# A change to a kernel

A Trainium2 kernel in raw Bass. Each change is traced through the code before it is run; then its result is given, and at the end why.

## The inputs

From the reference program:

~~~python
kernel_name = 'mk_vit_tower_postln_d4_tok_img1024_r4_d58ed1'
~~~

The reference program's inputs, by name, type and shape:

~~~text
x: float32 [32, 3, 96, 96]
L0_tok_W_lin: float32 [256, 768]
L0_tok_b_lin: float32 [256]
L0_tok_class_token: float32 [1, 1, 256]
L0_tok_position_embeddings: float32 [1, 37, 256]
L0_attn_w_attn: float32 [256, 768]
L0_attn_b_attn: float32 [768]
L0_attn_w_proj: float32 [256, 256]
L0_attn_b_proj: float32 [256]
L0_ffn_w1: float32 [1024, 256]
L0_ffn_b1: float32 [1024]
L0_ffn_w2: float32 [256, 1024]
L0_ffn_b2: float32 [256]
L1_attn_Wq: float32 [256, 512]
L1_attn_Wk: float32 [256, 512]
L1_attn_Wv: float32 [256, 512]
L1_attn_Wa: float32 [256, 512]
L1_attn_ba: float32 [512]
L1_attn_Wo: float32 [512, 256]
L1_attn_gamma: float32 [256]
L1_attn_beta: float32 [256]
L1_ffn_w1: float32 [256, 1024]
L1_ffn_b1: float32 [1024]
L1_ffn_w2: float32 [1024, 256]
L1_ffn_b2: float32 [256]
L2_attn_W_qkv: float32 [768, 256]
L2_attn_b_qkv: float32 [768]
L2_attn_W_o: float32 [256, 256]
L2_attn_b_o: float32 [256]
L2_ffn_router_kernel_DE: float32 [256, 8]
L2_ffn_kernel_gating_EDF: float32 [8, 256, 512]
L2_ffn_kernel_up_EDF: float32 [8, 256, 512]
L2_ffn_kernel_down_EFD: float32 [8, 512, 256]
L3_attn_w_down_q: float32 [128, 256]
L3_attn_w_down_kv: float32 [128, 256]
L3_attn_w_up_q: float32 [1024, 128]
L3_attn_w_up_k: float32 [1024, 128]
L3_attn_w_up_v: float32 [1024, 128]
L3_attn_w_out: float32 [256, 1024]
L3_attn_ln_scale: float32 [256]
L3_attn_ln_bias: float32 [256]
L3_ffn_clip_x: float32 [1]
L3_ffn_clip_down: float32 [1]
L3_ffn_w_gate: float32 [704, 256]
L3_ffn_w_up: float32 [704, 256]
L3_ffn_w_down: float32 [256, 704]
~~~

## The kernel

This version passes the check below. Parts that the changes do not touch are left out, as marked.

~~~python
import concourse.bass as bass
from concourse import mybir
from contextlib import ExitStack
F32 = mybir.dt.float32
F32R = mybir.dt.float32r
BF16 = mybir.dt.bfloat16
I32 = mybir.dt.int32
U32 = mybir.dt.uint32
ALU = mybir.AluOpType
ACT = mybir.ActivationFunctionType
AX = mybir.AxisListType
B, T, D = 32, 37, 256
PER = 3
R = PER * T
NT = -(-B // PER)
KD = D // 128
# ... lines 17 to 31 left out
def after(eng, sem, n):
    if not isinstance(n, int) or n > 0:
        eng.wait_ge(sem, n)
# ... lines 35 to 47 left out
class Core:
    def __init__(self, nc, dram):
        self.nc, self.dram = nc, dram
        sb = nc.alloc_sbuf_tensor
# ... lines 52 to 60 left out
        self.psum = nc.alloc_psum_tensor("psum", [128, 8, 512], F32)
        self.loaded = {}
    def bank(self, n):
        return self.psum[:, n, :]
    def weights(self, stage, parts):
        at, views, loads = [0, 0], {}, []
        for name, rows, n, small in parts:
# ... lines 68 to 91 left out
def load_next(sp, loads, sem):
    for dst, src in loads:
        sp.dma_start(dst, src).then_inc(sem, 16)
# ... lines 95 to 100 left out
def cols(ap, n, w):
    return ap.rearrange("p (n w) -> p n w", n=n, w=w)
# ... lines 103 to 105 left out
        mm = core.nc.tensor.matmul(out, left[a], right[b], start=first and n == 0, stop=last and n == len(passes) - 1)
    return mm
def embed(core, weights, tables, mine, next_loads, next_sem):
    nc, X = core.nc, core.X
    nf = 6
    RING = 4
    with ExitStack() as stack:
        st = Stage(core, stack, "embed")
        sb = lambda n, s, d=F32: stack.enter_context(nc.sbuf_tensor(n, s, d))
# ... lines 115 to 122 left out
        with nc.Block() as block:
            @block.sync
            def _(sp):
                for n, c in enumerate(THIRDS):
                    sp.dma_start(wl[:, c], wl_dram[:, c]).then_inc(w_in[n], 16)
                for t in range(NT):
                    after(sp, low, t - RING + 1)
                    sp.dma_start(ring[:, t % RING], core.dram["patches"][t]).then_inc(patches_in[t % RING], 16)
# ... lines 131 to 133 left out
            def _(pool):
# ... lines 135 to 137 left out
                load_next(pool, next_loads, next_sem)
            @block.scalar
            def _(act):
                for t in range(NT):
                    if t == 0:
                        for n, c in enumerate(THIRDS):
                            act.wait_ge(w_in[n], 16)
                            nc.scalar.activation(wp[0][:, c], wl[:, c], ACT.Copy).then_inc(w_high, 1)
                    act.wait_ge(patches_in[t % RING], 16 * (t // RING + 1))
                    after(act, y_ps, t - 1)
                    nc.scalar.activation(xp[0][:, t % 2], ring[:, t % RING], ACT.Copy).then_inc(high, 1)
# ... lines 149 to 183 left out
IMGS = 6
UNITS = [(u, list(range(2 * u, min(2 * u + 2, NT))), list(range(IMGS * u, min(IMGS * u + IMGS, B)))) for u in range(-(-B // IMGS))]
NU = len(UNITS)
NP = B // 2
PR = 64 + T
# ... lines 189 to 191 left out
def v_phases(units, phase=1):
    return len([1 for u, f in V_PHASES if u < units - 1 or (u == units - 1 and f <= phase)])
def pairs_of(units):
    return min(3 * units, NP)
def head_of(cq, e):
    return 8 * (cq % 2) + 2 * (cq // 2) + e
def pair_attention(core, name, w, mine, next_loads, next_sem, scale, prep=None, route=None):
    nc, X = core.nc, core.X
    NC2 = 2 * R
    S0, PTB, OB, M1, M2 = 0, 4, 5, 6, 7
# ... lines 202 to 204 left out
    with ExitStack() as stack:
        st = Stage(core, stack, name)
        sb = lambda n, s, d=F32: stack.enter_context(nc.sbuf_tensor(f"{name}_{n}", s, d))
        xT = sb("xT", [128, 2, KD, NC2])
# ... lines 209 to 222 left out
        (xT_ps, xT_done, q_ps, q_done, k_ps, k_done, v_ps, v_done, s_ps, shifted, exp_done, pt_ps, pt_done, o_ps, o_done,
         oT_ps, oT_done, y_ps, z_done, var_ready, norm_done, xb_done, zeroed, set_up) = st.sems(
# ... lines 225 to 236 left out
        def width(u):
            return len(UNITS[u][2]) * T
        def at(img):
            return (img % IMGS) * T
        with nc.Block() as block:
            @block.sync
            def _(sp):
                load_next(sp, next_loads, next_sem)
                if route:
                    sp.wait_ge(blank_set, 1)
                    sp.dma_start(core.dram["expert_sums"][SUMS:SUMS + B * T, :].rearrange("(p n) d -> p n d", p=2 * T),
                                 blank[:2 * T].unsqueeze(1).broadcast_to([2 * T, B // 2, D])).then_inc(blank_out, 16)
                    for u in range(NU - 1):
                        sp.wait_ge(norm_done, u + 1)
                        for table, sem in (("expert_rows", route.rows_out), ("expert_sums", route.sums_out)):
                            by_row = core.dram[table][2 * u * R:2 * (u + 1) * R, :].rearrange("(t p) d -> p t d", p=R)
                            for rows in (slice(0, 96), slice(96, R)):
                                sp.dma_start(by_row[rows], X[rows, 2 * u:2 * (u + 1), :]).then_inc(sem, 16)
                    sp.wait_ge(blank_out, 16)
# ... lines 256 to 293 left out
            def _(act):
                act.wait_ge(mine[0], mine[1])
                def x_T(u):
                    act.wait_ge(xT_ps, u + 1)
                    after(act, v_ps, v_phases(u - 1))
                    tiles = UNITS[u][1]
                    if len(tiles) == 2:
                        nc.scalar.activation(xT[:, u % 2].rearrange("p c (t r) -> p c t r", t=2),
                                             core.bank(M1)[:, 0:4 * R].rearrange("p (t c r) -> p c t r", t=2, c=KD), ACT.Copy).then_inc(xT_done, 1)
                    else:
                        nc.scalar.activation(xT[:, u % 2, :, 0:2 * T], cols(core.bank(M1)[:, 0:KD * R], KD, R)[:, :, T:R], ACT.Copy).then_inc(xT_done, 1)
# ... lines 305 to 320 left out
                def exps(s):
                    act.wait_ge(shifted, s + 1)
                    nc.scalar.activation(P[:PR, s % 2, :, 0:T], P[:PR, s % 2, :, 0:T], ACT.Exp, scale=scale).then_inc(exp_done, 1)
                def p_T(s, half):
                    act.wait_ge(pt_ps, 2 * s + half + 1)
                    after(act, o_ps, s - 1)
                    nc.scalar.activation(PT[:PR, s % 2, 4 * half:4 * half + 4].rearrange("p n (b q) -> p n b q", b=2),
                                         cols(core.bank(PTB)[:PR, 0:512], 4, 128).rearrange("p n (b q) -> p n b q", b=2)[:, :, :, 0:T], ACT.Copy).then_inc(pt_done, 1)
# ... lines 329 to 337 left out
                for s in range(STEPS):
# ... lines 339 to 353 left out
                    if route and s == NP:
                        for b in range(ROUTED // 2):
                            act.wait_ge(rt_ps, b + 1)
                            bank = core.bank(M1 if b == 3 else S0 + b)
                            nc.scalar.activation(route.XT[:, :, 2 * b * R:2 * (b + 1) * R].rearrange("p c (t r) -> p c t r", t=2),
                                                 bank[:, 0:2 * KD * R].rearrange("p (t c r) -> p c t r", t=2, c=KD), ACT.Copy).then_inc(rt_done, 1)
                    if prep and 12 <= s < 16:
                        i, part = (s - 12) // 2, prep.quarters[s - 12]
                        act.wait_ge(p_scales, 1)
                        nc.scalar.activation(part, part, ACT.Copy, bias=ROUND, scale=prep.inv[:, i:i + 1]).then_inc(p_scaled, 1)
            @block.vector
            def _(dve):
# ... lines 366 to 369 left out
                nc.vector.tensor_copy(mask[:PR], w["pair_mask"].unsqueeze(1).broadcast_to([PR, 4, T])).then_inc(set_up, 1)
                nc.vector.memset(core.bank(OB)[:PR, 0:272], 1.0).then_inc(set_up, 1)
                def shift(s):
                    dve.wait_ge(s_ps, s + 1)
# ... lines 374 to 377 left out
                    nc.vector.tensor_tensor(P[:PR, s % 2].rearrange("p (j h) k -> p j h k", j=4)[:, :, :, 0:T], scores,
                                            peaks.unsqueeze(3).broadcast_to([PR, 4, 4, T]), ALU.subtract).then_inc(shifted, 1)
                def normalise(s):
# ... lines 381 to 386 left out
                    nc.vector.tensor_tensor(O[:PR, s % 2].rearrange("p c (e d) -> p c e d", e=2),
                                            o[:, :, 0:32].rearrange("p c (e d) -> p c e d", e=2),
                                            r.unsqueeze(3).broadcast_to([PR, 8, 2, 16]), ALU.mult).then_inc(o_done, 1)
                def v_out(u, phase):
# ... lines 391 to 394 left out
                    for e in range(2):
                        rows = slice(64 * e, 64 * e + T)
# ... lines 397 to 400 left out
                def residual(u):
# ... lines 402 to 405 left out
                    nc.vector.tensor_tensor(z[:R, p, 0:n], cols(core.bank(M2)[:R, 0:n * D], n, D), xb[:R, p, 0:n], ALU.add).then_inc(z_done, 1)
# ... lines 407 to 415 left out
                for s in range(STEPS):
# ... lines 417 to 429 left out
                    if prep and s == 3:
                        dve.wait_ge(next_sem, 16 * len(next_loads))
# ... lines 432 to 447 left out
            def _(pe):
                pe.wait_ge(mine[0], mine[1])
                def x_T(u):
# ... lines 451 to 455 left out
                    mm.then_inc(xT_ps, 1)
# ... lines 457 to 463 left out
                def q_project(u):
                    pe.wait_ge(xT_done, u + 1)
                    after(pe, v_done, v_phases(u))
                    project(u, core.bank(M2), 0, q_ps)
                def k_project(u):
                    pe.wait_ge(xT_done, u + 1)
# ... lines 470 to 483 left out
                def score(s):
# ... lines 485 to 491 left out
                    for c in range(2):
                        for b in range(2):
                            a = at(2 * s + b)
                            for j in range(4):
                                rows = slice(32 * j, 32 * j + 32)
# ... lines 497 to 499 left out
                    mm.then_inc(s_ps, 1)
                def p_T(s, half):
                    pe.wait_ge(exp_done, s + 1)
# ... lines 503 to 528 left out
                def o_project(u):
                    pe.wait_ge(oT_done, pairs_of(u + 1))
                    pe.wait_ge(q_done, min(u + 3, NU))
# ... lines 532 to 538 left out
                def routed_T():
                    pe.wait_ge(shifted, NP)
                    pe.wait_ge(v_done, v_phases(NU, 0))
# ... lines 542 to 549 left out
                def routed_logits(first, last):
                    pe.wait_ge(rt_done, last // 2)
                    pe.wait_ge(next_sem, 16 * len(next_loads))
# ... lines 553 to 560 left out
                for s in range(STEPS):
# ... lines 562 to 568 left out
                    if 1 <= s <= NP:
                        p_T(s - 1, 0)
                    if u + 1 < NU:
# ... lines 572 to 579 left out
                    if 1 <= s <= NP:
                        p_T(s - 1, 1)
                    if u + 1 < NU and s % 3 == 0:
# ... lines 583 to 585 left out
                    if u + 1 < NU and s % 3 == 2 and images_of(u + 1, 1):
                        v_project(u + 1, 1)
                    if 1 <= s <= NP:
                        values(s - 1)
                    if route and s == NP:
# ... lines 591 to 593 left out
                o_project(NU - 1)
        st.clear()
def latent_attention(core, w, mine, next_loads, next_sem, scale, prep, lead):
    nc, X = core.nc, core.X
    NC2 = 2 * R
    S0, PTB, UB, M1, M2, M3 = 0, 2, 3, 5, 6, 7
    NQK, RING = 8, 12
    FIRST_BANKS = (0, 1, 3, 4)
    with ExitStack() as stack:
        st = Stage(core, stack, "L3")
        sb = lambda n, s, d=F32: stack.enter_context(nc.sbuf_tensor(f"L3_{n}", s, d))
        xin = lead.xin
        xT = sb("xT", [128, 2, KD, NC2])
# ... lines 607 to 613 stand in the diff
        mx, rc = sb("mx", [128, 2, 16]), sb("rc", [128, 2, 16])
        OT = sb("OT", [128, 8, RING * T])
# ... lines 616 to 624 stand in the diff
        wuq, wuk, wuv = w["L3_wuq"], w["L3_wuk"], w["L3_wuv"]
        wo = cols(w["L3_wo"], 8, D)
# ... lines 627 to 632 stand in the diff
            return slice(img % IMGS * T, (img % IMGS + 1) * T)
        TILE_AT = {4: 0, 5: 1, 7: 2, 8: 3, 10: 4, 11: 5, 13: 6, 14: 7, 15: 8, 16: 9}
        def projected(s):
            return sum(at <= s for at in TILE_AT)
        def pairs_for(t):
            return min((PER * t + PER - 1) // 2, NP - 1) + 1
        def turns(s):
            u, k = unit_of(s), s % 3
            return [(u + 1, n) for n in ((0, 1, 2), (3, 4, 5), (6, 7))[k]] if u + 1 < NU else []
# ... lines 642 to 648 stand in the diff
                    n = len(UNITS[u][1])
                    after(pool, xT_ps, u)
                    pool.wait_ge(pvar, u)
                    nc.gpsimd.tensor_tensor(prs[:R, 0:n], pmv[:R, 0:n, 1], core.eps[:R].broadcast_to([R, n]), ALU.add)
                    pool.drain()
                    nc.gpsimd.tensor_tensor(prs[:R, 0:n], prs[:R, 0:n], core.nhalf[:R, 0:n], ALU.pow)
                    pool.drain()
                    for m, t in enumerate(UNITS[u][1]):
                        last = nc.gpsimd.tensor_scalar(xin[:R, m], X[:R, t, :], pmv[:R, m, 0:1], prs[:R, m:m + 1], ALU.subtract, ALU.mult)
                    last.then_inc(x_staged, 1)
                def combine(u, n):
                    i, e = NQK * u + n, slice(0, width(u))
                    pool.wait_ge(turned, i + 1)
                    after(pool, s_ps, pairs_of(u - 1))
                    dst, a, b = (qT if n < 4 else kT)[:, u % 2, n % 4], by_cos[:, i % 2], by_sin[:, i % 2]
                    nc.gpsimd.tensor_tensor(dst[:, 0, e], a[:, 0, e], b[:, 1, e], ALU.subtract)
                    nc.gpsimd.tensor_tensor(dst[:, 1, e], a[:, 1, e], b[:, 0, e], ALU.add).then_inc(rotated, 1)
                def normalise(s):
                    pool.wait_ge(sum_ready, s + 1)
                    nc.gpsimd.tensor_tensor(P[:PR, s % 2, :, 0:T], P[:PR, s % 2, :, 0:T], rc[:PR, s % 2].unsqueeze(2).broadcast_to([PR, 16, T]),
                                            ALU.mult).then_inc(p_ready, 1)
                def norm(u):
                    p, n = u % 2, len(UNITS[u][1])
# ... lines 672 to 676 left out
                    for m, t in enumerate(UNITS[u][1]):
# ... lines 678 to 684 left out
                for s in range(NP + 1):
                    u, k = unit_of(s), s % 3
# ... lines 687 to 689 left out
                    if s < NP:
# ... lines 691 to 693 left out
                    if k == 0 and u + 2 < NU:
# ... lines 695 to 697 left out
                norm(NU - 2)
                norm(NU - 1)
            @block.scalar
            def _(act):
                act.wait_ge(mine[0], mine[1])
# ... lines 703 to 709 stand in the diff
                        dst = xT[:, u % 2, c, 0:width(u)]
                        if n == 2:
                            a, d = src[:, :, c, :], dst.rearrange("p (t r) -> p t r", t=2)
                        else:
                            a, d = src[:, 0, c, T:R], dst
                        last = nc.scalar.activation(d, a, ACT.Identity, bias=w["L3_bias"][:, c:c + 1], scale=w["L3_scale"][:, c:c + 1])
                    last.then_inc(xT_done, 1)
# ... lines 717 to 726 stand in the diff
                    nc.scalar.activation(U[:, half], core.psum[:, UB:UB + 2, 0:8 * T], ACT.Copy).then_inc(u_done, 1)
                def exps(s):
                    act.wait_ge(shifted, s + 1)
                    nc.scalar.activation(P[:PR, s % 2, :, 0:T], P[:PR, s % 2, :, 0:T], ACT.Exp, scale=scale).then_inc(exp_done, 1)
                def p_T(s, half):
                    act.wait_ge(pt_ps, 2 * s + half + 1)
                    after(act, u_ps, 2 * (s - 1))
                    nc.scalar.activation(PT[:PR, s % 2, 4 * half:4 * half + 4].rearrange("p n (b q) -> p n b q", b=2),
                                         cols(core.bank(PTB)[:PR, 0:512], 4, 128).rearrange("p n (b q) -> p n b q", b=2)[:, :, :, 0:T], ACT.Copy).then_inc(pt_done, 1)
                def o_T(s, half):
                    at = 2 * s % RING * T
                    act.wait_ge(o_ps, 2 * s + half + 1)
                    after(act, y_ps, (2 * s + 1 - RING) // PER + 1)
                    nc.scalar.activation(OT[:, 4 * half:4 * half + 4, at:at + 2 * T], cols(core.bank(M3)[:, 0:8 * T], 4, 2 * T), ACT.Copy).then_inc(oT_done, 1)
                x_T(0)
# ... lines 742 to 749 stand in the diff
                        p_T(s - 1, 0)
                    if s < NP:
                        exps(s)
                    if k == 2 and u + 2 < NU:
                        x_T(u + 2)
                    if s >= 1:
                        p_T(s - 1, 1)
                    if k == 2 and u + 2 < NU:
                        c_out(u + 2)
                    if s >= 1:
# ... lines 760 to 767 stand in the diff
                        act.wait_ge(p_scales, 1)
                        for part, i in prep.thirds(s - 8):
                            last = nc.scalar.activation(part, part, ACT.Copy, bias=ROUND, scale=prep.inv[:, i:i + 1])
                        last.then_inc(p_scaled, 1)
            @block.vector
            def _(dve):
                def input_stats(u):
                    after(dve, x_staged, u - 1)
                    for m, t in enumerate(UNITS[u][1]):
                        nc.vector.bn_stats(pstat[:R, m], X[:R, t, :])
                    dve.drain()
                    for m in range(len(UNITS[u][1])):
                        last = nc.vector.bn_aggr(pmv[:R, m], pstat[:R, m])
                    last.then_inc(pvar, 1)
                def turn(u, n):
                    i, k = NQK * u + n, len(UNITS[u][2])
                    bank = core.bank(M1 if u else FIRST_BANKS[n % 4])
                    src = cols(bank[:, 0:2 * NC2], 2, NC2)[:, :, 0:k * T].rearrange("p h (i t) -> p h i t", i=k)
                    dve.wait_ge(qk_ps, i + 1)
                    after(dve, rotated, i - 1)
# ... lines 788 to 790 left out
                    last.then_inc(turned, 1)
                def shift(s):
                    dve.wait_ge(s_ps, s + 1)
                    peaks = mx[:PR, s % 2].rearrange("p (j h) -> p j h", j=2)
# ... lines 795 to 797 left out
                    nc.vector.tensor_tensor(P[:PR, s % 2].rearrange("p (j h) k -> p j h k", j=2)[:, :, :, 0:T], scores,
                                            peaks.unsqueeze(3).broadcast_to([PR, 2, 8, T]), ALU.subtract).then_inc(shifted, 1)
                def sums(s):
                    dve.wait_ge(exp_done, s + 1)
                    after(dve, p_ready, s - 1)
                    nc.vector.tensor_reduce(rc[:PR, s % 2], P[:PR, s % 2, :, 0:T], AX.X, ALU.add)
                    dve.drain()
                    nc.vector.reciprocal(rc[:PR, s % 2], rc[:PR, s % 2]).then_inc(sum_ready, 1)
                def residual(t):
# ... lines 807 to 810 left out
                    nc.vector.scalar_tensor_tensor(z[:R, p, m], X[:R, t, :], 2.0, core.bank(M2)[:R, 0:D], ALU.mult, ALU.add).then_inc(z_done, 1)
# ... lines 812 to 824 left out
                for s in range(NP + 1):
# ... lines 826 to 839 left out
                    if k == 2 and u + 3 < NU:
                        input_stats(u + 3)
                    if s == 5:
                        dve.wait_ge(next_sem, 16 * len(next_loads))
# ... lines 844 to 855 left out
                    if s >= NP - 1:
# ... lines 857 to 866 left out
            def _(pe):
                pe.wait_ge(mine[0], mine[1])
                def x_T(u):
                    after(pe, x_staged, u)
                    after(pe, xT_done, min(u, 1))
                    after(pe, oT_done, 2 * (3 * (u - 2) + 1))
                    for m, t in enumerate(UNITS[u][1]):
                        for c in range(KD):
                            mm = nc.tensor.transpose(core.bank(M3)[:, (m * KD + c) * R:(m * KD + c + 1) * R], xin[:R, m, c * 128:(c + 1) * 128],
                                                     core.ident[:R, :R])
                    mm.then_inc(xT_ps, 1)
# ... lines 878 to 884 stand in the diff
                                                  start=kd == 0, stop=kd == KD - 1)
                    mm.then_inc(c_ps, 1)
                def up(u, n):
                    i, g = NQK * u + n, n % 4
                    pe.wait_ge(c_done, u + 1)
                    after(pe, turned, i if u else i - 3)
                    bank = core.bank(M1 if u else FIRST_BANKS[n % 4])
                    wu = wuq if n < 4 else wuk
                    for h in range(2):
# ... lines 894 to 911 stand in the diff
                    pe.wait_ge(rotated, NQK * (u + 1))
                    after(pe, shifted, s)
                    if rows2:
                        pe.wait_ge(half_ps, s + 1)
                    for g in range(4):
                        for b in range(2):
                            for h in range(2):
                                for j in range(2):
                                    rows = slice(64 * rows2 + 32 * j, 64 * rows2 + 32 * j + 32)
                                    at = (4 * rows2 + g) * T
                                    mm = nc.tensor.matmul(core.bank(S0 + j)[64 * b:64 * b + T, at:at + T],
                                                          qT[rows, u % 2, g, h, own(2 * s + b)], kT[rows, u % 2, g, h, own(2 * s + b)],
                                                          start=h == 0, stop=h == 1)
                    mm.then_inc(s_ps if rows2 else half_ps, 1)
                def p_T(s, half):
                    pe.wait_ge(p_ready, s + 1)
                    after(pe, pt_done, 2 * s + half)
                    for i in range(4):
                        cq = 4 * half + i
                        mm = nc.tensor.transpose(core.bank(PTB)[:PR, 128 * i:128 * i + PR],
                                                 P[:PR, s % 2, 2 * cq:2 * cq + 2].rearrange("p e k -> p (e k)")[:, 0:PR], core.ident[:PR, :PR])
# ... lines 933 to 944 stand in the diff
                    pe.wait_ge(u_done, 2 * s + half + 1)
                    after(pe, oT_done, 2 * s + half)
                    for i in range(4):
                        for e in range(2):
                            head = 2 * (4 * half + i) + e
                            mm = nc.tensor.matmul(core.bank(M3)[64 * e:64 * e + 64, 2 * i * T:2 * (i + 1) * T], wuv[:, 64 * head:64 * (head + 1)],
                                                  U[:, half, e, 2 * i * T:2 * (i + 1) * T], start=True, stop=True)
                    mm.then_inc(o_ps, 1)
# ... lines 953 to 959 stand in the diff
                    first = min(PER * t, B - PER) % RING * T
                    for c in range(8):
                        mm = nc.tensor.matmul(core.bank(M2)[:R, 0:D], OT[:, c, first:first + R], wo[:, c, :], start=c == 0, stop=c == 7)
                    mm.then_inc(y_ps, 1)
                def weights_T(i):
                    s, b, used = prep.ROUNDS[i]
                    pe.wait_ge(p_quantised, 3)
                    if used is None:
                        pe.wait_ge(turned, NQK * NU)
                    elif used < 0:
                        pe.wait_ge(shifted, NP)
                    else:
                        pe.wait_ge(pT_done, used + 1)
                    for dst, src in prep.pieces(i, core.bank(b)):
                        rows = src.shape[0]
                        mm = nc.tensor.transpose(dst, src, core.identb[:rows, :rows])
                    mm.then_inc(pT_ps, 1)
                x_T(0)
                latents(0)
                for n in range(NQK):
                    up(0, n)
# ... lines 981 to 988 stand in the diff
                    u, k = unit_of(s), s % 3
                    todo = turns(s)
                    if s < NP:
                        score(s, 0)
                        score(s, 1)
                    if s == NP:
# ... lines 995 to 1000 left out
                    if k == 2 and u + 2 < NU:
# ... lines 1002 to 1004 left out
                    if s in TILE_AT and k == 1 and s < NP:
# ... lines 1006 to 1009 left out
                    if k == 2 and u + 2 < NU:
# ... lines 1011 to 1013 left out
                    if s in TILE_AT and (k != 1 or s == NP):
# ... lines 1015 to 1017 left out
                    if s >= 1:
                        gather(s - 1, 1)
                    if s == NP:
                        weights_T(3)
                    if s >= 1:
# ... lines 1023 to 1030 stand in the diff
                        up(*late[1])
                    if s == NP - 1:
                        weights_T(0)
                o_project(NT - 1, NP)
        st.clear()
def decay_attention(core, w, mine, next_loads, next_sem):
    nc, X = core.nc, core.X
    nh, hd, DI = 8, 64, 512
    with ExitStack() as stack:
        st = Stage(core, stack, "L1a")
        sb = lambda n, s, d=F32: stack.enter_context(nc.sbuf_tensor(f"L1a_{n}", s, d))
        xin = sb("xin", [128, 2, D])
        xT = [sb("xT_high", [128, 2, KD, R], F32R), sb("xT_low", [128, 2, KD, R], F32R)]
# ... lines 1044 to 1062 left out
        (pvar, x_staged, xT_ps, xT_high, xT_low, q_ps, q_done, k_ps, k_done, n2_ready, rn_ready, v_ps, v_done, a_ps, a_clamped,
         la_high, la_low, e_ps, e_done, qT_ps, qs_done, kT_ps, kT_done, ks_done, s_ps, s_done, oT_ps, oT_done,
         y_ps, z_done, var_ready, rstd_ready, norm_done, set_up, w_high, w_low, mask_turn, rstd_of_first, x_first) = st.sems(
            "pvar x_staged xT_ps xT_high xT_low q_ps q_done k_ps k_done n2_ready rn_ready v_ps v_done a_ps a_clamped "
            "la_high la_low e_ps e_done qT_ps qs_done kT_ps kT_done ks_done s_ps s_done oT_ps oT_done "
            "y_ps z_done var_ready rstd_ready norm_done set_up w_high w_low mask_turn rstd_of_first x_first")
        wo = cols(w["L1_wo"], 4, D)
        with nc.Block() as block:
            @block.sync
            def _(sp):
                load_next(sp, next_loads, next_sem)
            @block.gpsimd
            def _(pool):
# ... lines 1076 to 1079 left out
                def body(i, p):
                    if isinstance(i, int) and i == 0:
                        pool.wait_ge(pvar, 1)
                        rstd_on_pool(core, prs[:R, 0], pmv[:R, 0, 1:2]).then_inc(rstd_of_first, 1)
                    elif live(i, 0):
                        after(pool, xT_ps, i - 1)
                        pool.wait_ge(pvar, i + 1)
# ... lines 1087 to 1094 left out
                        nc.gpsimd.tensor_tensor(xin[:R, p], xin[:R, p], w["L1_beta"], ALU.add).then_inc(x_staged, 1)
# ... lines 1096 to 1106 left out
            def _(act):
                act.wait_ge(mine[0], mine[1])
                for n, c in enumerate("akqv"):
                    nc.scalar.activation(W[0][:, n], cols(w[f"L1_w{c}"], KD, DI), ACT.Copy).then_inc(w_high, 1)
                def body(i, p):
# ... lines 1112 to 1122 left out
                    if F:
                        act.wait_ge(xT_ps, f + 1)
                        after(act, a_ps, f - 1)
                        nc.scalar.activation(xT[0][:, pf], cols(core.bank(5)[:, 0:KD * R], KD, R), ACT.Copy).then_inc(xT_high, 1)
# ... lines 1127 to 1129 left out
                    if O:
                        act.wait_ge(oT_ps, t + 1)
                        after(act, y_ps, t - 1)
                        nc.scalar.activation(OT[:, pt], cols(core.bank(4)[:, 0:4 * R], 4, R), ACT.Copy).then_inc(oT_done, 1)
                    if G:
                        act.wait_ge(kT_ps, g + 1)
                        after(act, ks_done, NBLK * g)
                        nc.scalar.activation(kT[:], cols(core.bank(5)[:, 0:4 * R], 4, R), ACT.Copy).then_inc(kT_done, 1)
                    if F:
# ... lines 1139 to 1141 left out
                        nc.scalar.activation(k[:R, pf], core.bank(7)[:R, :], ACT.Copy).then_inc(k_done, 1)
# ... lines 1143 to 1148 left out
                        nc.scalar.activation(laT[0][:R, pf], la[:R, pf], ACT.Copy).then_inc(la_high, 1)
                        act.wait_ge(q_ps, f + 1)
                        after(act, qT_ps, f - 1)
                        nc.scalar.activation(q[:R, pf], core.bank(6)[:R, :], ACT.Copy).then_inc(q_done, 1)
                tile_loop(act, body, 4)
            @block.vector
            def _(dve):
                def input_stats(i, p):
                    nc.vector.bn_stats(pstat[:R, p], X[:R, i, :])
                    dve.drain()
                    nc.vector.bn_aggr(pmv[:R, p], pstat[:R, p]).then_inc(pvar, 1)
# ... lines 1160 to 1175 left out
                def body(i, p):
# ... lines 1177 to 1185 left out
                    if F:
                        dve.wait_ge(xT_high, f + 1)
                        nc.vector.tensor_tensor(xT[1][:, pf], cols(core.bank(5)[:, 0:KD * R], KD, R), xT[0][:, pf], ALU.subtract).then_inc(xT_low, 1)
# ... lines 1189 to 1218 left out
                    if O:
                        dve.wait_ge(y_ps, t + 1)
                        nc.vector.scalar_tensor_tensor(z[:R, pt], X[:R, t, :], 2.0, core.bank(4)[:R, 0:D],
                                                       ALU.mult, ALU.add).then_inc(z_done, 1)
# ... lines 1223 to 1236 left out
                    if G:
                        dve.wait_ge(s_ps, g + 1)
# ... lines 1239 to 1244 left out
            def _(pe):
# ... lines 1246 to 1251 left out
                def body(i, p):
# ... lines 1253 to 1267 left out
                    if F:
                        if isinstance(f, int) and f == 0:
                            pe.wait_ge(x_first, 1)
                        else:
                            pe.wait_ge(x_staged, f)
# ... lines 1273 to 1276 left out
                        mm.then_inc(xT_ps, 1)
# ... lines 1278 to 1315 left out
                    if G:
# ... lines 1317 to 1326 left out
                        mm.then_inc(s_ps, 1)
# ... lines 1328 to 1336 left out
        self.core = core
# ... lines 1338 to 1372 left out
        mm = core.nc.tensor.matmul(core.bank(LOGITS)[:R, t * 8:(t + 1) * 8], XT[:, c, t * R:(t + 1) * R], router[:, c, :],
                                   start=c == 0, stop=c == KD - 1)
# ... lines 1375 to 1382 left out
        sb = lambda n, s, d=F32: stack.enter_context(core.nc.sbuf_tensor(f"lead_{n}", s, d))
# ... lines 1384 to 1387 left out
        sb = lambda n, s, d=F32: stack.enter_context(nc.sbuf_tensor(f"int8_{n}", s, d))
# ... lines 1389 to 1394 left out
class GluWeights:
    I = 704
    CH = [(c * 128, min(128, 704 - c * 128)) for c in range(-(-704 // 128))]
# ... lines 1398 to 1401 left out
        sb = lambda n, s, d=F32: stack.enter_context(nc.sbuf_tensor(f"glu_{n}", s, d))
# ... lines 1403 to 1414 left out
    def pieces(self, i, bank):
        out = []
        for n, (kind, b) in enumerate(self.GROUPS_OF[i]):
            for u in range(2):
                c = 2 * b + u
                o, rows = self.CH[c]
                for k in range(KD):
                    at = n * 512 + (u * KD + k) * 128
# ... lines 1423 to 1427 left out
    def columns(self, i, bank):
        out = []
        for n, (kind, b) in enumerate(self.GROUPS_OF[i]):
            src = bank.bitcast(BF16)[:, n * 512:(n + 1) * 512]
            if kind == "d":
                for u in range(2):
                    rows = self.CH[2 * b + u][1]
# ... lines 1435 to 1441 left out
    return core.nc.vector.tensor_reduce(out, src, AX.X, ALU.max, apply_absolute_value=True)
# ... lines 1443 to 1446 left out
def pe_transpose_x(core, pe, XT_ps, src, ident, bf, evacuated, ready=None):
    nc = core.nc
    w = R + 1 if bf else R
    for n in range(0, NT, 2):
# ... lines 1451 to 1454 left out
        bank = core.bank(4 + b % 4)
        if bf:
            bank = bank.bitcast(BF16)
        for t in range(n, min(n + 2, NT)):
            for c in range(KD):
                at = ((t - n) * KD + c) * w
                mm = nc.tensor.transpose(bank[:, at:at + R], src(t, c), ident)
        mm.then_inc(XT_ps, 1)
def act_evacuate_x(core, act, XT_ps, XT, bf, evacuated):
    nc = core.nc
    w = R + 1 if bf else R
    for n in range(0, NT, 2):
# ... lines 1467 to 1469 left out
        bank = core.bank(4 + b % 4)
# ... lines 1471 to 1474 left out
        nc.scalar.activation(dst, src, ACT.Copy).then_inc(evacuated, 1)
# ... lines 1476 to 1493 left out
    bank = core.bank(4 + b % 4).bitcast(BF16)
# ... lines 1495 to 1497 left out
    def __init__(self, core, st, sb, groups=GROUPS):
        self.core, self.groups = core, groups
# ... lines 1500 to 1537 left out
def int8_ffn(core, w, mine, next_loads, next_sem, prep):
    nc, X = core.nc, core.X
    nf = 8
    with ExitStack() as stack:
        st = Stage(core, stack, "L0f")
        sb = lambda n, s, d=F32: stack.enter_context(nc.sbuf_tensor(f"L0f_{n}", s, d))
# ... lines 1544 to 1569 left out
        with nc.Block() as block:
            @block.sync
            def _(sp):
                load_next(sp, next_loads, next_sem)
# ... lines 1574 to 1628 left out
            def _(act):
                nc.scalar.activation(warm[:], core.eps[:], ACT.Gelu)
                act.wait_ge(in_scale, 1)
                for t0, k in (GROUPS[0], GROUPS[2]):
                    nc.scalar.activation(XR[:R, t0:t0 + k], X[:R, t0:t0 + k], ACT.Copy, bias=ROUND, scale=inv[:R, 0:1]).then_inc(x_scaled, 1)
                def x_out(b):
                    act.wait_ge(xt_ps, b + 1)
                    src, dst = x_columns(core, XT, b)
                    nc.scalar.activation(dst, src, ACT.Copy).then_inc(xt_done, 1)
# ... lines 1638 to 1647 left out
                for t in range(NT):
                    after(act, hq_done, len([a for a in on_dve if a <= t - 4]))
                    nc.scalar.activation(HR[:, t % 4], H[:, :, t * R:(t + 1) * R], ACT.Copy, bias=ROUND, scale=inv[:, 1:2]).then_inc(h_scaled, 1)
# ... lines 1651 to 1705 left out
def fixed_point_ffn(core, w, mine, next_loads, next_sem):
# ... lines 1707 to 1711 left out
    with ExitStack() as stack:
        st = Stage(core, stack, "L1f")
        sb = lambda n, s, d=F32: stack.enter_context(nc.sbuf_tensor(f"L1f_{n}", s, d))
# ... lines 1715 to 1717 left out
        A = sb("sum", [128, 1, W6])
        N, EX, C, S = sb("rounded", [128, 3, W6]), sb("excess", [128, 4, W6]), sb("clipped", [128, 2, W6]), sb("segment", [128, 2, W6])
# ... lines 1720 to 1742 left out
        with nc.Block() as block:
            @block.sync
            def _(sp):
                load_next(sp, next_loads, next_sem)
# ... lines 1747 to 1751 left out
            def _(act):
                def x_out(b):
# ... lines 1754 to 1756 left out
                    nc.scalar.activation(XT[:, :, 2 * b * R:(2 * b + m) * R].rearrange("p c (t r) -> p t c r", t=m), src, ACT.Copy).then_inc(xt_done, 1)
                def enter(n):
# ... lines 1759 to 1772 left out
                    nc.scalar.activation(part(N, n), part(A, n), ACT.Copy, bias=FINE).then_inc(rounded, 1)
# ... lines 1774 to 1882 left out
            def _(pe):
                def x_T(b):
                    after(pe, xt_done, b - 3)
                    for t in range(2 * b, min(2 * b + 2, NT)):
                        for c in range(KD):
                            at = ((t - 2 * b) * KD + c) * R
# ... lines 1889 to 1932 left out
def experts_ffn(core, w, mine, next_loads, next_sem, route, lead):
    nc, X = core.nc, core.X
    NEX, NF = 8, 512
    WE = 3 * KD * 512
    RING = 6
    rows, sums = core.dram["expert_rows"], core.dram["expert_sums"]
# ... lines 1939 to 1942 left out
    with ExitStack() as stack:
        st = Stage(core, stack, "L2f")
        sb = lambda n, s, d=F32: stack.enter_context(nc.sbuf_tensor(f"L2f_{n}", s, d))
        EW = sb("EW", [128, NEX, WE])
        W1 = sb("W1", [128, WE])
        GATE, UP, DOWN = (slice(n * KD * NF, (n + 1) * KD * NF) for n in range(3))
# ... lines 1949 to 1952 left out
        at = (RING + 2) * D
# ... lines 1954 to 1961 left out
        nothing = sb("nothing", [1, 2 * D], BF16)
# ... lines 1963 to 1976 left out
        both, rank = sb("both", [128, NT, NEX], BF16), sb("rank", [128, NT, NEX])
# ... lines 1978 to 1995 left out
        def by_tile(dram, p, t0, k):
            return dram[t0 * R:(t0 + k) * R, :].rearrange("(t p) d -> p t d", p=R)[p]
        with nc.Block() as block:
# ... lines 1999 to 2302 left out
            def _(pe):
                pe.wait_ge(mine[0], mine[1])
                for b in range(ROUTED // 2, NXB):
                    for t in range(2 * b, min(2 * b + 2, NT)):
                        for c in range(KD):
                            at = ((t - 2 * b) * KD + c) * R
# ... lines 2309 to 2343 left out
                def half(j, bank, part, sem):
                    for c in range(KD):
                        own = EW[:, expert[j], part.start + c * NF:part.start + (c + 1) * NF]
# ... lines 2347 to 2361 left out
                for j in range(NS + 1):
# ... lines 2363 to 2386 left out
                    if j >= 1:
# ... lines 2388 to 2390 left out
                        for c in range(4):
                            own = EW[:, expert[j - 1], DOWN.start + c * D:DOWN.start + (c + 1) * D]
# ... lines 2393 to 2400 left out
def quantised_glu(core, w, mine, out, prep):
    nc, X = core.nc, core.X
    CH, NC_ = prep.CH, prep.NC
    with ExitStack() as stack:
        st = Stage(core, stack, "L3f")
        sb = lambda n, s, d=F32: stack.enter_context(nc.sbuf_tensor(f"L3f_{n}", s, d))
# ... lines 2407 to 2601 left out
def tower(nc, dram, out):
    core = Core(nc, dict(dram, expert_rows=nc.dram_tensor("expert_rows", (B * T, D), F32).ap(),
                         expert_sums=nc.dram_tensor("expert_sums", (2 * SUMS, D), F32).ap()))
# ... lines 2605 to 2642 left out
    def row(a, rows=R):
# ... lines 2644 to 2721 left out
def kernel(**inputs):
# ... lines 2723 to 2727 left out
    dram = {n: nc.dram_tensor(n, a.shape, mybir.dt.from_np(a.dtype), kind="ExternalInput").ap() for n, a in arrays.items()}
# ... lines 2729 to 2732 left out
~~~

## The check

Each version is built for the chip and then run in the instruction-level simulator with its race detector on. The run must end, and the outputs must be finite and agree with the reference within bounds. A version can fail by a data race, a semaphore race, a deadlock, NaN or inf, wrong values, a read of memory that it has not written, or a refusal by the build. The simulator fills memory that was never written with NaN and refuses most reads of bytes that still belong to an earlier tile. The race detector takes semaphore waits and drains, with what follows from them, as order. Queue order serves between TensorE's matmuls and transposes, except in the row-tile case below; on another engine it does not order a compute instruction's write after an earlier compute instruction's read, whatever the distance. It also counts as data races, when nothing orders them, two engines on one PSUM bank and 32-partition quadrant, reads included; two matmuls from different row tiles of one tiling mode into one bank and quadrant; and two Pool instructions in which different Q7 cores both read or both write the same 16 partitions, the cores being counted from each operand's start partition. A wait on an engine's compute instruction covers its earlier compute instructions. Most reads of SBUF or PSUM bytes last written under another tensor's name are refused, padding included.

## Change 1, to the kernel above

~~~diff
--- before.py
+++ after.py
@@ -607,7 +607,7 @@
         cT = sb("cT", [128, 2, 2, NC2])
         by_cos, by_sin = sb("by_cos", [128, 2, 2, NC2]), sb("by_sin", [128, 2, 2, NC2])
         qT, kT = sb("qT", [128, 2, 4, 2, NC2]), sb("kT", [128, 2, 4, 2, NC2])
-        c_nat = sb("c_nat", [128, 6, 2, 128])
+        c_nat, by_tile = sb("c_nat", [128, 2, IMGS, 128]), sb("by_tile", [128, 2, 2, 128])
         U = sb("U", [128, 2, 2, 8 * T])
         P = sb("P", [128, 2, 16, 64])
         PT = sb("PT", [128, 2, 8, 2 * T])
@@ -616,9 +616,9 @@
         z = sb("z", [128, 2, 2, D])
         stat, mv, rs = sb("stat", [128, 2, 2, 6]), sb("mv", [128, 2, 2, 2]), sb("rs", [128, 2, 2])
         pstat, pmv, prs = sb("pstat", [128, 2, 6]), sb("pmv", [128, 2, 2]), sb("prs", [128, 2])
-        (pvar, x_staged, xT_ps, xT_done, c_ps, c_done, qk_ps, turned, rotated, nat_ps, nat_done, half_ps, s_ps, shifted, exp_done, sum_ready, p_ready,
+        (pvar, x_staged, xT_ps, xT_done, c_ps, c_done, qk_ps, turned, rotated, nat_ps, nat_done, nat_moved, half_ps, s_ps, shifted, exp_done, sum_ready, p_ready,
          pt_ps, pt_done, u_ps, u_done, o_ps, oT_done, y_ps, z_done, var_ready, norm_done, zeroed, gaps_set) = st.sems(
-            "pvar x_staged xT_ps xT_done c_ps c_done qk_ps turned rotated nat_ps nat_done half_ps s_ps shifted exp_done sum_ready p_ready "
+            "pvar x_staged xT_ps xT_done c_ps c_done qk_ps turned rotated nat_ps nat_done nat_moved half_ps s_ps shifted exp_done sum_ready p_ready "
             "pt_ps pt_done u_ps u_done o_ps oT_done y_ps z_done var_ready norm_done zeroed gaps_set")
         p_scales, p_scaled, p_quantised, pT_ps, pT_done = st.sems("p_scales p_scaled p_quantised pT_ps pT_done")
         wdq, wdkv = cols(w["L3_wdq"], KD, 128), cols(w["L3_wdkv"], KD, 128)
@@ -627,6 +627,10 @@
         scores = core.psum[:PR, S0:S0 + 2, 0:8 * T].rearrange("p j (h k) -> p j h k", h=8)
         def width(u):
             return len(UNITS[u][2]) * T
+        def rows_of(u):
+            return R if len(UNITS[u][1]) == 2 else width(u)
+        def moves(units):
+            return 16 * sum(2 * min(PER, len(UNITS[u][2])) for u in range(units))
         def unit_of(s):
             return s // 3
         def own(img):
@@ -642,7 +646,16 @@
         with nc.Block() as block:
             @block.sync
             def _(sp):
-                load_next(sp, next_loads, next_sem)
+                for u in range(NU):
+                    n = len(UNITS[u][1])
+                    sp.wait_ge(nat_done, u + 1)
+                    after(sp, u_ps, 2 * pairs_of(u - 1))
+                    for i in range(min(PER, len(UNITS[u][2]))):
+                        for e in range(2):
+                            sp.dma_start(c_nat[64 * e:64 * e + T, u % 2].rearrange("p (m i) c -> p m i c", m=2)[:, 0:n, i],
+                                         by_tile[i * T:(i + 1) * T, u % 2, 0:n]).then_inc(nat_moved, 16)
+                    if u == 0:
+                        load_next(sp, next_loads, next_sem)
             @block.gpsimd
             def _(pool):
                 def stage(u):
@@ -703,7 +716,7 @@
                 def x_T(u):
                     act.wait_ge(xT_ps, u + 1)
                     after(act, c_ps, u - 1)
-                    after(act, nat_ps, pairs_of(u - 1))
+                    after(act, nat_ps, u - 1)
                     n = len(UNITS[u][1])
                     src = core.bank(M3)[:, 0:n * KD * R].rearrange("p (t c r) -> p t c r", t=n, c=KD)
                     for c in range(KD):
@@ -717,10 +730,12 @@
                 def c_out(u):
                     act.wait_ge(c_ps, u + 1)
                     nc.scalar.activation(cT[:, u % 2, :, 0:width(u)], cols(core.bank(M2)[:, 0:2 * NC2], 2, NC2)[:, :, 0:width(u)], ACT.Copy).then_inc(c_done, 1)
-                def nat_out(s):
-                    act.wait_ge(nat_ps, s + 1)
-                    after(act, u_ps, 2 * (s - 5))
-                    nc.scalar.activation(c_nat[:PR, s % 6], cols(core.bank(M2)[:PR, 0:256], 2, 128), ACT.Copy).then_inc(nat_done, 1)
+                def nat_out(u):
+                    n, rows = len(UNITS[u][1]), rows_of(u)
+                    act.wait_ge(nat_ps, u + 1)
+                    after(act, nat_moved, moves(u - 1))
+                    nc.scalar.activation(by_tile[:rows, u % 2, 0:n], cols(core.bank(M2)[:rows, 256 * (u % 2):256 * (u % 2) + 128 * n], n, 128),
+                                         ACT.Copy).then_inc(nat_done, 1)
                 def u_out(s, half):
                     act.wait_ge(u_ps, 2 * s + half + 1)
                     after(act, o_ps, 2 * s + half - 1)
@@ -742,8 +757,8 @@
                 c_out(0)
                 x_T(1)
                 c_out(1)
-                for p in range(3):
-                    nat_out(p)
+                nat_out(0)
+                nat_out(1)
                 for s in range(NP + 1):
                     u, k = unit_of(s), s % 3
                     if s >= 1:
@@ -760,8 +775,8 @@
                         u_out(s - 1, 0)
                         u_out(s - 1, 1)
                         o_T(s - 1, 0)
-                    if s + 3 < NP:
-                        nat_out(s + 3)
+                    if k == 2 and u + 2 < NU:
+                        nat_out(u + 2)
                     if s >= 1:
                         o_T(s - 1, 1)
                     if 8 <= s < 14:
@@ -878,7 +893,8 @@
                 def latents(u):
                     pe.wait_ge(xT_done, u + 1)
                     after(pe, c_done, min(u, 1))
-                    after(pe, nat_done, 3 * u - 1 if u > 1 else 0)
+                    after(pe, nat_done, u if u > 1 else 0)
+                    after(pe, z_done, projected(3 * u - 5) if u > 1 else 0)
                     for n, wd in ((0, wdq), (1, wdkv)):
                         for kd in range(KD):
                             mm = nc.tensor.matmul(core.bank(M2)[:, n * NC2:n * NC2 + width(u)], wd[:, kd, :], xT[:, u % 2, kd, 0:width(u)],
@@ -894,18 +910,14 @@
                         mm = nc.tensor.matmul(bank[:, h * NC2:h * NC2 + width(u)], wu[:, (2 * g + h) * 128:(2 * g + h + 1) * 128],
                                               cT[:, u % 2, n // 4, 0:width(u)], start=True, stop=True)
                     mm.then_inc(qk_ps, 1)
-                def naturals(s):
-                    u, k = unit_of(s), s % 3
+                def naturals(u):
+                    rows, at = rows_of(u), 256 * (u % 2)
                     pe.wait_ge(c_done, max(u + 1, 2))
-                    after(pe, nat_done, s)
-                    if k == 2 and u + 1 < NU:
-                        pe.wait_ge(c_done, u + 2)
-                    after(pe, z_done, projected(s - 3))
-                    for b in range(2):
+                    after(pe, z_done, projected(3 * u - 4) if u > 1 else 0)
+                    for m in range(len(UNITS[u][1])):
                         for kd in range(KD):
-                            for e in range(2):
-                                mm = nc.tensor.matmul(core.bank(M2)[64 * e:64 * e + T, b * 128:(b + 1) * 128], xT[:, u % 2, kd, own(2 * s + b)], wdkv[:, kd, :],
-                                                      start=kd == 0, stop=kd == KD - 1)
+                            mm = nc.tensor.matmul(core.bank(M2)[:rows, at + m * 128:at + (m + 1) * 128], xT[:, u % 2, kd, m * R:m * R + rows], wdkv[:, kd, :],
+                                                  start=kd == 0, stop=kd == KD - 1)
                     mm.then_inc(nat_ps, 1)
                 def score(s, rows2):
                     u = unit_of(s)
@@ -933,12 +945,12 @@
                     mm.then_inc(pt_ps, 1)
                 def gather(s, half):
                     pe.wait_ge(pt_done, 2 * s + half + 1)
-                    pe.wait_ge(nat_done, s + 1)
+                    pe.wait_ge(nat_moved, moves(unit_of(s) + 1))
                     after(pe, u_done, 2 * s + half)
                     for b in range(2):
                         for e in range(2):
                             rows = slice(64 * e, 64 * e + T)
-                            mm = nc.tensor.matmul(cols(core.bank(UB + e)[:, 0:8 * T], 4, 2 * T)[:, :, b * T:(b + 1) * T], c_nat[rows, s % 6, b, :],
+                            mm = nc.tensor.matmul(cols(core.bank(UB + e)[:, 0:8 * T], 4, 2 * T)[:, :, b * T:(b + 1) * T], c_nat[rows, unit_of(s) % 2, (2 * s + b) % IMGS, :],
                                                   PT[rows, s % 2, 4 * half:4 * half + 4, b * T:(b + 1) * T], start=True, stop=True)
                     mm.then_inc(u_ps, 1)
                 def values(s, half):
@@ -953,7 +965,7 @@
                 def o_project(t, s):
                     u, k = unit_of(s), s % 3
                     pe.wait_ge(oT_done, 2 * pairs_for(t))
-                    pe.wait_ge(nat_done, min(s + 3, NP))
+                    pe.wait_ge(nat_done, min((s + 3) // 3 + 1, NU))
                     if k == 2 and u + 2 < NU:
                         pe.wait_ge(c_done, u + 3)
                     after(pe, z_done, t)
@@ -981,8 +993,8 @@
                     if n == 3:
                         x_T(1)
                         latents(1)
-                for p in range(3):
-                    naturals(p)
+                naturals(0)
+                naturals(1)
                 pe.wait_ge(zeroed, 1)
                 pe.wait_ge(gaps_set, 1)
                 for s in range(NP + 1):
@@ -1023,8 +1035,8 @@
                         values(s - 1, 0)
                     if s == NP:
                         weights_T(4)
-                    if s + 3 < NP:
-                        naturals(s + 3)
+                    if k == 2 and u + 2 < NU:
+                        naturals(u + 2)
                     if s >= 1:
                         values(s - 1, 1)
                     if len(late) > 1:
~~~

### Trace

1. The hunks in order.
- Allocation: `c_nat` becomes [128, 2, IMGS, 128]; `by_tile` [128, 2, 2, 128] is new.
- Semaphore `nat_moved` is new. Helpers `rows_of` and `moves` are new.
- SP: per unit, it waits on `nat_done` and `u_ps`, then issues two DMAs per image position from `by_tile` to `c_nat`. `load_next` moves behind unit 0.
- ACT `x_T`: the wait on `nat_ps` counts units. `nat_out(u)` reads bank M2, columns from 256*(u%2), and writes `by_tile`. Its call sites change.
- PE `latents`: the waits on `nat_done` and `z_done` change. `naturals(u)` writes M2 per tile, and its `nat_done` wait is gone. `gather` waits on `nat_moved`. `o_project` has a new `nat_done` count. The call sites change.

2. Constants: NT = 11, NU = 6, NP = 16. Units 0 to 4 have 2 tiles and 6 images; unit 5 has tile 10 and images 30, 31. `rows_of` is 111, and 74 for unit 5. `moves(1)` = 96, `moves(5)` = 480, `moves(6)` = 544.

3. Is the layout right? For two tiles, `xT` column m*111 + i*37 + token is image 3m+i, so PSUM row i*37 + token of tile m holds it. The DMA takes `by_tile[i * T:(i + 1) * T, u % 2, 0:n]` to slot (m, i), flat index 3m+i. `gather` reads `(2 * s + b) % IMGS`, the same index. In unit 5, ACT `x_T` puts source columns `T:R` at 0..73, so rows 0..36 are image 30 and 37..73 image 31; slots 0 and 1 match 30%6 and 31%6. Both partition halves e = 0, 1 are written for each image, on the rows `gather` reads. No unwritten element is read.

4. Are operands legal? Each matmul output is 128 fp32 columns inside one bank, from partition 0, with at most 111 rows. The ACT read spans at most 256 columns within M2, ending at 512 at most for odd u. DMA touches SBUF only, and its patterns, those starting at partitions 37 or 74 included, step partitions in dim 0 alone. Space changes by 6144 - 6144 + 2048 bytes per partition; the total cannot be formed from printed lines.

5. Are slot reuses covered? `c_nat` slot u%2: SP waits `u_ps` >= 2*pairs_of(u-1). For u=2 that is 6, the three pairs of unit 0, whose gathers are the old readers. For `by_tile`, `nat_out(2)` waits `nat_moved` >= 96, meant as unit 0's moves. For `xT`, ACT `x_T(2)` waits `nat_ps` >= 1, which is `naturals(0)`, the last natural reader of slot 0. The counts themselves fit.

6. Can something wait for ever? `o_project` at s=4 asks for `nat_done` >= 3; `naturals(2)` was issued at s=2. At s=5 it asks for min(8//3+1, 6) = 3, while `naturals(3)` comes later in that step, so it is not required. At s=16 it asks for 6; `naturals(5)` is at s=11. `naturals(3)` at s=5 asks for `z_done` >= projected(5) = 2, and the second projection is issued earlier in s=5. `latents(3)` asks for projected(4) = 1, from s=4. ACT `nat_out(3)` at s=5 asks for `moves(2)` = 192; SP's unit 1 DMAs need `nat_done` 2 and no `u_ps`. No cycle appears on the printed lines.

7. Now bank M2 in the prologue. The removed block of `naturals` held `after(pe, nat_done, s)`: a later natural waited for ACT to finish reading the earlier one. PE now runs
`naturals(0)` then `naturals(1)`.
The first waits `c_done` >= 2 and its last matmul makes `nat_ps` = 1. ACT, having finished `c_out(1)`, passes `act.wait_ge(nat_ps, u + 1)` with u=0 and reads M2 rows 0..110, columns 0..255.

8. What holds `naturals(1)` back from that read? Its waits are `pe.wait_ge(c_done, max(u + 1, 2))` = 2, already met before `nat_out(0)`, and `after(pe, z_done, ... if u > 1 else 0)`, which is nothing. It therefore issues four matmuls into M2 rows 0..110, columns 256..511, right behind `naturals(0)`. ACT's read and PE's writes are in the same 2 KiB bank and in all four quadrants. The columns are disjoint, which does not help: the Trainium skill's PSUM page says any two engines on one bank and 32-partition quadrant collide even at disjoint columns. The 256*(u%2) split avoids an overwrite only.

9. Could another edge close it? Between these calls PE has no other line. `nat_done` is first waited on later, and ACT's `nat_out(0)` precedes its own `nat_out(1)` but says nothing to PE. ACT's `after(act, nat_moved, moves(u - 1))` is 0 for u=0, and `nat_ps` >= 1 does not cover the second natural. Nothing orders the pair.

10. Do later trips repeat it? `latents(2)` waits `nat_done` >= 2, then `naturals(2)` waits `c_done` >= 3, so ACT is out of the bank. With u=3, `latents(3)` waits `nat_done` >= 3. Those trips are ordered; the break is only in the prologue.

11. A second matter is `nat_moved`. SP issues unit 0's six DMAs, then unit 1's six after `nat_done` >= 2, with no wait on unit 0's completion. `gather(0, 0)` waits for 96. The Trainium skill's DMA page says completion is not FIFO per issuing engine and that two DMAs in flight sharing one semaphore can fill each other's count. Unit 1's increments may help meet 96 while a unit 0 piece is missing. That is a semaphore race too, arising later than the M2 overlap: it needs unit 1's moves, which need `nat_out(1)`.

12. Weighing: the M2 collision comes first in time, and PE has its next matmuls ready exactly when ACT's read becomes ready. The shared DMA count is the second fault. The forecast is a data race, PE writing in `naturals(1)` against ACT reading in `nat_out(0)` on bank M2, with the semaphore race as the alternative first report.

Verdict before the run: it fails with a data race (chance of passing: 4 in 100).

### Result

The version failed with a data race.

~~~text
PsumBankConflict: PSUM bank conflict (core 0): Activation READ(psum) and the earlier PE WRITE(psum) both use PSUM bank 6, partitions 0-31, and nothing orders them: the earlier instruction is PE instruction #4061 and engine Activation is only synchronized with PE instructions through #4057.
Prior Instruction I-12560 :  PE Matmult out=[dt.float32@psum_set+3456:[[4096, 111], [1, 128]]] in=[dt.float32@weights_odd_set+384:[[6400, 128], [1, 128]], dt.float32@L3_xT_set+777:[[888, 128], [1, 111]]] start_tensor_calc=False stop_tensor_calc=True tile_size=(128, 128) tile_position=(0, 0)  update:S[L3_nat_ps]++1
Current Instruction I-11650 : ACT Activation wait:S[L3_nat_ps]>=1 out=[dt.float32@L3_by_tile_set:[[512, 111], [1, 256]]] in=[dt.float32@psum_set+3072:[[4096, 111], [1, 256]], 0, 1, 0] func=ActivationFunctionType.Copy  update:S[L3_nat_done]++1
~~~

## Trying a fix

Steps 7 to 9 found it: PE #4061, offset 3456, is the last matmul of `naturals(1)`; ACT's read at 3072 is `nat_out(0)`. Restore the `nat_done` wait, counted in units. Step 11's shared `nat_moved` count also needs SP to await earlier units' moves before issuing more.

~~~diff
--- before.py
+++ after.py
@@ -651,4 +651,5 @@
                     sp.wait_ge(nat_done, u + 1)
                     after(sp, u_ps, 2 * pairs_of(u - 1))
+                    after(sp, nat_moved, moves(u))
                     for i in range(min(PER, len(UNITS[u][2]))):
                         for e in range(2):
@@ -914,4 +915,5 @@
                     rows, at = rows_of(u), 256 * (u % 2)
                     pe.wait_ge(c_done, max(u + 1, 2))
+                    after(pe, nat_done, u)
                     after(pe, z_done, projected(3 * u - 4) if u > 1 else 0)
                     for m in range(len(UNITS[u][1])):
~~~

`naturals(1)` now follows `nat_out(0)`; later units already had that order through `latents`. Unit 1's increments now follow the 96 that `gather(0, 0)` and `nat_out(2)` count, and likewise later. Neither wait closes a cycle: `nat_out(0)` needs only `naturals(0)`, and unit u's moves need only earlier moves. The remaining risk is a bank M2 user or an ordering on left-out lines that the first report hid. Chance of passing: 88 in 100.

The patched version passed the check.

The run confirms that the patched version passes; it was not run on a chip. The patch cures both faults, though no run tested the SP wait alone. It gives up overlap between different units' moves, and PE's overlap of `naturals(1)` with the first read. The forecast's "unit u's moves need only earlier moves" is false: SP also waits for `nat_done` and, from unit 2, `u_ps`.

## Why change 1 failed

Two engines on one bank and 32-partition quadrant need an order even at disjoint columns. The check states this, and the Trainium skill's PSUM page adds the hardware error and mostly wrong read data. The removed `after(pe, nat_done, s)` protected these lines before; a chip would be harmed if the two accesses overlap in time. For the DMA count, an uncounted increment is safe only when ordered after the wait or after the counted increments.

The trace in hindsight. The forecast was right. Steps 7 to 9 decided it: the removed wait, the same bank at disjoint columns, and no other edge. Step 6 rested partly on left-out lines, for the order of the second projection within s=5; the patched version ran to its end with no deadlock. Step 11's second fault, units 0 and 1 sharing `nat_moved` while both may be in flight, was never reported by a run, since the first one stopped at the bank conflict. By the DMA page it is real. The patched version does not have it: `after(sp, nat_moved, moves(u))` puts each unit's increments after those of all earlier units.

To carry over. When a per-step PSUM evacuation is regrouped and a wait for the reader is dropped, check the first back-to-back calls for a PE write into a bank and 32-partition quadrant that another engine is still reading. Disjoint columns there do not replace an order between the two. When DMAs of several units share one semaphore, check also that a later unit's increments cannot fill an earlier unit's count.
